# A change to a kernel

A Trainium2 kernel in Tile. Each change is traced through the code before it is run; then its result is given, and at the end why.

## The inputs

From the reference program:

~~~python
kernel_name = 'mk_pixart_seq_d1_seqx_r2_67aa4b'
~~~

The reference program's inputs, by name, type and shape:

~~~text
x: float32 [16, 1024, 512]
ctx_1024: float32 [16, 64, 512]
cond_1024: float32 [16, 512]
L0_xcond_Wq: float32 [512, 512]
L0_xcond_bq: float32 [512]
L0_xcond_Wkv: float32 [512, 1024]
L0_xcond_bkv: float32 [1024]
L0_xcond_Wp: float32 [512, 512]
L0_xcond_bp: float32 [512]
L0_xcond_Wss_q: float32 [512, 1024]
L0_xcond_bss_q: float32 [1024]
L0_xcond_Wss_kv: float32 [512, 1024]
L0_xcond_bss_kv: float32 [1024]
~~~

## The kernel

This version passes the check below. Parts that the changes do not touch are left out, as marked.

~~~python
import math
from contextlib import ExitStack
import concourse.bass as bass
import concourse.tile as tile
from concourse import mybir
from concourse._compat import with_exitstack
from concourse.masks import make_identity
F32 = mybir.dt.float32
AF = mybir.ActivationFunctionType
ALU = mybir.AluOpType
AX = mybir.AxisListType
PSUM = bass.MemoryType.PSUM
# ... lines 13 to 32 left out
):
# ... lines 34 to 39 left out
    HPC = P // DH
    TB = 512
    NT = TB // P
    BPB = LQ // TB
    NB = B * BPB
# ... lines 45 to 52 left out
    big = ctx.enter_context(tc.tile_pool(name="big", bufs=1))
# ... lines 54 to 96 left out
    def load_residual(i):
        tag = "r" if i < NB - 1 else "x"
# ... lines 99 to 121 left out
        at = 0
# ... lines 123 to 131 left out
        at = j * H + m * half
# ... lines 133 to 147 left out
    def load_projection(again=False):
        src = w_p.rearrange("(c p) o -> p c o", p=P)
        if again:
# ... lines 151 to 472 left out
        w, at = w_p_sb if v == 7 else w_q_sb, HO + k % 2 * P
# ... lines 474 to 484 left out
    def feature_quarters(i, v, eng=nc.gpsimd):
        tt, x, t = eng.tensor_tensor, feature_quarter(i, v), t_quarters
        tt(t[:, 0:2], x[:, 1, 0:2, :], x[:, 0:2, 0, :], ALU.subtract)
        tt(t[:, 2], x[:, 1, 1, :], t[:, 0], ALU.subtract)
        tt(t[:, 3], x[:, 0, 1, :], t[:, 2], ALU.subtract)
# ... lines 490 to 548 left out
    for g, at in GROUPS.items():
# ... lines 550 to 606 left out
    def paired(i):
        return i < NB - 2
    s_tiles, m_tiles = {}, {}
    s_banks = {}
    def score_products(i, z):
# ... lines 612 to 625 left out
        if i < NB - 1:
# ... lines 627 to 639 left out
    def copied(i, z, e):
        nc.scalar.copy(s_tiles[i, z][:, 2 * e : 2 * e + 2, :], s_banks[i, z][e])
    def scores(i, z, crossed=False):
        score_products(i, z)
        maximum(i, z, 0)
        copied(i, z, 1 if crossed else 0)
        maximum(i, z, 1)
        copied(i, z, 0 if crossed else 1)
# ... lines 648 to 658 left out
    def maxima(i):
        m = small.tile([P, HPC * NJ], F32, tag="m", name=f"m_{i}", bufs=2)
        both(m, m_tiles.pop(i), ALU.max)
        mb_tiles[i] = spread(i, m, f"mb_{i}", other=i == NB - 1)
# ... lines 663 to 665 left out
    def lowered(i, e):
        rs = slice(2 * e, 2 * e + 2)
        nc.vector.tensor_tensor(
            s_tiles[i, 1][:, rs, :], s_banks[i, 1][e], mb_tiles[i][:, rs, :], ALU.subtract
        )
    def subtract_half(i, z, e):
        rs = slice(2 * e, 2 * e + 2)
        s = s_tiles[i, z][:, rs, :]
        nc.gpsimd.tensor_tensor(s, s, mb_tiles[i][:, rs, :], ALU.subtract)
    l_tiles = {}
    raw_tiles = {}
    def weights(i, z):
        s = p = s_tiles[i, z]
        if z == 1 and paired(i):
            raw_tiles[i] = s
            p = s_tiles[i, z] = big.tile([P, HPC, TB], F32, tag="big3", name=f"p_{i}")
        nc.scalar.activation(p, s, AF.Exp, scale=SCALE)
    def swapped(i):
        for g in range(2):
            at = 64 * g
            nc.sync.dma_start(s_tiles[i, 1][at : at + 32], s_tiles[i, 0][at + 32 : at + 64])
    def exchanged(i, k):
        s0, s1 = s_tiles[i, 0], s_tiles[i, 1]
        if k == 0:
            raw_tiles[i] = big.tile([P, HPC, TB], F32, tag="big3", name=f"p_{i}")
        t = raw_tiles[i]
        for g in range(2):
            lo, hi = slice(64 * g, 64 * g + 32), slice(64 * g + 32, 64 * g + 64)
            dst, src = ((t[lo], s0[hi]), (t[hi], s1[hi]), (s0[hi], s1[lo]))[k]
            nc.sync.dma_start(dst, src)
        if k == 2:
            s_tiles[i, 1] = raw_tiles.pop(i)
    def weights_whole(i, z):
        nc.scalar.activation(s_tiles[i, z], s_tiles[i, z], AF.Exp, scale=SCALE)
    def again(i, g):
        at = 64 * g
        nc.scalar.activation(
            s_tiles[i, 0][at + 32 : at + 64], raw_tiles[i][at : at + 32], AF.Exp, scale=SCALE
        )
        if g == 1:
            raw_tiles.pop(i)
# ... lines 707 to 717 left out
    def inverse(i):
# ... lines 719 to 721 left out
        vb_tiles[i] = spread(i, v, f"vb_{i}", other=i == NB - 1)
# ... lines 723 to 727 left out
    def total(i):
        if 0 < i < NB - 2:
# ... lines 730 to 747 left out
    def inverse_rows(i):
        lt = lt_tiles.pop(i)
        nc.vector.reciprocal(lt, lt)
        v = small.tile([P, NC, NJ], F32, tag="vr", name=f"vr_{i}", bufs=1)
        d = dram.tile([NC, 32, HPC, NJ], F32, tag="lt", name=f"ltd_{i}")
        nc.sync.dma_start(d.rearrange("c a r j -> (c a) r j"), lt)
        for r in range(HPC):
            nc.sync.dma_start(v[32 * r : 32 * r + 32], d[:, :, r, :].rearrange("c a j -> a c j"))
        vt_rows[i] = v
    def reciprocal_rows(i):
        lt = lt_tiles.pop(i)
        v = small.tile([P, 2, 32], F32, tag="vr", name=f"vr_{i}", bufs=1)
        d = dram.tile([2, P, 32], F32, tag="lt", name=f"ltd_{i}")
        flat = lt.rearrange("p r j -> p (r j)")
        nc.vector.reciprocal(flat, flat)
        nc.vector.transpose(v.rearrange("p k a -> p (k a)"), flat)
        nc.sync.dma_start(d.rearrange("k x a -> x k a"), v)
        vt_rows[i] = d
    def read_rows(i, rs=range(HPC)):
        if rs[0] == 0:
            vb_tiles[i] = qpool.tile([P, NC, TB], F32, tag="vb", name=f"vb_{i}", bufs=1)
        for r in rs:
            src = vt_rows[i][r // 2].rearrange("(c k j) a -> k c (j a)", c=NC, k=2)
            src = src[r % 2 : r % 2 + 1].to_broadcast([32, NC, TB])
            nc.sync.dma_start(vb_tiles[i][32 * r : 32 * r + 32], src)
        if rs[-1] == HPC - 1:
            vt_rows.pop(i)
    def spread_rows(i, cs=range(NC)):
        n = len(cs)
        v = vt_rows[i][:, cs[0] : cs[-1] + 1, :].rearrange("p c j -> p (c j)")
        if cs[0] == 0:
            vb_tiles[i] = qpool.tile([P, NC, TB], F32, tag="vb", name=f"vb_{i}", bufs=1)
        nc.vector.transpose(
            vb_tiles[i][:, cs[0] : cs[-1] + 1, :].rearrange("p c q -> p (c q)"),
            v.unsqueeze(2).to_broadcast([P, n * NJ, 32]),
        )
        if cs[-1] == NC - 1:
            vt_rows.pop(i)
    def divided(i, es=None):
# ... lines 787 to 790 left out
        if es[0] == 0:
            pool, tag = (big, "big2") if i == NB - 2 else (opool, "ot")
# ... lines 793 to 837 left out
    def mixed(i, es=(0, 1)):
        if es[0] == 0:
            if i == NB - 2:
# ... lines 841 to 882 left out
    def acc_bank(i, n):
        if i == NB - 1 and n == 2:
            return 4
        return (2 if n in (1, 6, 5, 3) else 3) - (2 if i in (NB - 3, NB - 1) else 0)
    z_halves = []
    def biased(i, k):
        b = b_first if k == 2 else b_diff
        if i == NB - 1 and k == 2:
            pair = ps_s.tile([P, 2, TB], F32, tag="s", name=f"pp_{i}_0b")
            z_halves.append(bank(f"pp_{i}_0", 0))
            z_halves.append(pair[:, 0, :])
            acc[4] = pair[:, 1, :]
            for h in z_halves:
                nc.scalar.copy(h[:, :HO], b)
            return
        k = acc_bank(i, 1 if k == 2 else 7)
        acc[k] = bank(f"pp_{i}_{k}", k)
        b = b.unsqueeze(1).to_broadcast([P, 2, HO])
        nc.scalar.copy(acc[k].rearrange("p (t h) -> p t h", t=2), b)
# ... lines 902 to 925 left out
    def product(i, n):
        rows, cols = {
            1: (lambda: half_rows(i, 0, 0), lambda: half_weights(0, 0)),
            2: (lambda: half_rows(i, 0, 1), lambda: half_weights(1, 0)),
            3: (lambda: half_rows(i, 1, 1), lambda: wt[0][:, 3]),
            4: (lambda: half_rows(i, 0, 1), lambda: half_weights(1, 1)),
            5: (lambda: s1_tiles[i], lambda: wt[0][:, 0]),
            6: (lambda: s2_tiles[i], lambda: wt[0][:, 1]),
            7: (lambda: half_rows(i, 1, 0), lambda: wt[0][:, 2]),
        }[n]
        rows, cols = rows(), cols()
        k = acc_bank(i, n)
        if n == 2 and (i, 2) not in seeded and k < 4:
            acc[k] = bank(f"pp_{i}_{n}", k)
        for t in range(2):
            for c in range(HC):
                if i == NB - 1 and n in (1, 6, 5, 3):
                    to = z_halves[t][:, :HO]
                else:
                    to = acc[k][:, t * HO : (t + 1) * HO]
                nc.tensor.matmul(
                    to,
                    lhsT=rows[:, c, t * P : (t + 1) * P],
                    rhs=cols[:, c, :],
                    start=n == 2 and (i, 2) not in seeded and t == 0 and c == 0,
                    stop=c == HC - 1,
                    skip_group_check=True,
                )
# ... lines 954 to 967 left out
    def inner_weight_sums(v):
        w = lambda m, c: inner_weight(v, m, c)
        s = lambda k: inner_sum(v, k)
        tt = nc.gpsimd.tensor_tensor
        if v == 7:
            seventh_sums.append(const.tile([P, P], F32, tag="ident", name="seventh_sums"))
        tt(s(0), w(1, 0), w(1, 1), ALU.add)
        tt(s(1), s(0), w(0, 0), ALU.subtract)
        tt(s(2), w(0, 0), w(1, 0), ALU.subtract)
        tt(s(3), w(0, 1), s(1), ALU.subtract)
        if v == 1:
            b = const.tile([P, HO], F32, tag="first", name="first_bias")
            nc.gpsimd.tensor_copy(b[:, :P], b_first[:, :P])
            tt(b[:, P:], b_first[:, P:], b_first[:, :P], ALU.subtract)
            inner_bias[v] = b
        else:
            tt(b_diff[:, P:], b_diff[:, P:], b_diff[:, :P], ALU.subtract)
            inner_bias[v] = b_diff
    def inner_biased(i, v):
        k = acc_bank(i, v)
        acc[k] = bank(f"pp_{i}_{k}", k)
        nc.scalar.copy(acc[k][:, :HO], inner_bias[v])
        nc.scalar.copy(acc[k][:, HO:], zero.to_broadcast([P, HO]))
# ... lines 991 to 994 left out
    def inner_quarters(i, v, eng=nc.gpsimd):
        if v == 1:
            t = opool.tile([P, 4, P], F32, tag="s2", name=f"first_{i}")
        else:
            t = rpool.tile([P, HPC * TB], F32, tag="spread", name=f"seventh_{i}")
            t = t[:, : 4 * P].rearrange("p (k n) -> p k n", k=4)
        inner_tiles[i, v] = t
        x, tt = inner_rows(i, v), eng.tensor_tensor
        tt(t[:, 0:2], x[:, 1, 0:2, :], x[:, 0:2, 0, :], ALU.subtract)
        tt(t[:, 2], x[:, 1, 1, :], t[:, 0], ALU.subtract)
        tt(t[:, 3], x[:, 0, 1, :], t[:, 2], ALU.subtract)
    def inner_products(i, v, first):
        w = lambda m, c: inner_weight(v, m, c)
        s = lambda k: inner_sum(v, k)
        t, x = inner_tiles[i, v], inner_rows(i, v)
        if first:
            todo = (
                (0, w(0, 0), x[:, 0, 0, :]),
                (2, s(0), t[:, 0]),
                (1, s(2), t[:, 1]),
                (3, s(1), t[:, 2]),
            )
        else:
            todo = (
                (0, w(0, 1), x[:, 0, 1, :]),
                (2, s(3), x[:, 1, 1, :]),
                (1, w(1, 1), t[:, 3]),
            )
        for q, rhs, lhsT in todo:
            nc.tensor.matmul(
                acc[acc_bank(i, v)][:, q * P : (q + 1) * P],
                lhsT=lhsT,
                rhs=rhs,
                start=False,
                stop=True,
                skip_group_check=True,
            )
    def inner_copies(i, v):
        a = acc[acc_bank(i, v)].rearrange("p (k e n) -> p k e n", k=2, e=2)
        nc.scalar.copy(inner_tiles[i, v][:, 0:2], a[:, :, 0, :])
    def inner_adds(i, v):
        a, t, tt = acc[acc_bank(i, v)], inner_tiles[i, v], nc.vector.tensor_tensor
        both_ = a[:, P : 3 * P].rearrange("p (k n) -> p k n", k=2)
        tt(t[:, 2], a[:, 3 * P :], t[:, 0], ALU.add)
        tt(both_, both_, t[:, 2:3].to_broadcast([P, 2, P]), ALU.add)
        tt(a[:, 3 * P :], a[:, P : 2 * P], t[:, 1], ALU.add)
    def added(i, n):
# ... lines 1042 to 1044 left out
        if i < NB - 1 or n not in (1, 6, 5, 3):
            a = acc[k].rearrange("p (t h) -> p t h", t=2)
        if i == NB - 1:
# ... lines 1048 to 1258 left out
    copied(0, 0, 1)
# ... lines 1260 to 1263 left out
    copied(0, 0, 0)
# ... lines 1265 to 1282 left out
    copied(0, 1, 0)
# ... lines 1284 to 1296 left out
    copied(0, 1, 1)
# ... lines 1298 to 1313 left out
    weights(0, 0)
# ... lines 1315 to 1318 left out
    weights(0, 1)
# ... lines 1320 to 1340 left out
    swapped(0)
# ... lines 1342 to 1347 left out
    copied(1, 0, 1)
    copied(1, 0, 0)
    maximum(1, 0, 1)
    context_product('B', 'v', 6)
    again(0, 0)
# ... lines 1353 to 1355 left out
    inverse_rows(0)
# ... lines 1357 to 1364 left out
    again(0, 1)
# ... lines 1366 to 1368 left out
    copied(1, 1, 1)
    context_out('B', 'v', 5)
    copied(1, 1, 0)
# ... lines 1372 to 1397 left out
    weights(1, 0)
    query_product(2, 7)
    spread_rows(0)
# ... lines 1401 to 1408 left out
    query_product(2, 3)
    feature_sums(3, nc.gpsimd, (0,))
    turn(4, (1,))
    row_sums(0, 0)
    weights(1, 1)
    total(1)
    swapped(1)
    biased(0, 2)
    query_added(2, 4)
    feature_sums(3, nc.gpsimd, (1,))
    query_out(2, 3)
    q_stats(5, (3,))
    hidden(4, (3,))
    q_scale(5)
    turn(4, (2,))
    product(0, 1)
    added(0, 1)
    score_products(2, 0)
    copied(2, 0, 0)
    feature_sums(3, nc.gpsimd, (2,))
    maximum(2, 0, 1)
    copied(2, 0, 1)
    hidden(5, (2,))
    product(0, 2)
    query_product(3, 1)
    query_seed(3)
    maximum(2, 0, 0)
    score_products(2, 1)
    query_product(3, 6)
    turn(4, (3,))
    load_x(6)
    row_total(1)
    added(0, 2)
    query_product(3, 2)
    move(4, ks=(0,))
    again(1, 0)
    inverse_rows(1)
    weight_sums()
    move(4, ks=(1,))
    move(4, ks=(2,))
    biased(0, 3)
    maximum(2, 1, 1)
    maximum(2, 1, 0)
    maxima(2)
    product(0, 7)
    move(4, ks=(3,))
    row_sums(0, 1)
    product(0, 6)
    again(1, 1)
    hidden(5, (0,))
    subtract(2, zs=(0,))
    added(0, 7)
    product(0, 4)
    hidden(5, (1,))
    added(0, 6)
    q_stats(6, (0,))
    query_out(3, 2)
    query_out(3, 6)
    product(0, 5)
    q_stats(6, (1,))
    q_stats(6, (2,))
    q_stats(6, (3,))
    added(0, 5)
    feature_sums(3, nc.gpsimd, (3,))
    spread_rows(1)
    copied(2, 1, 1)
    copied(2, 1, 0)
    mix(1)
    product(0, 3)
    added(0, 4)
    subtract(2, zs=(1,))
    weights(2, 0)
    added(0, 3)
    divided(1)
    row_sums(1, 0)
    turn(5, (0,))
    turn(5, (1,))
    turn(5, (2,))
    hidden(5, (3,))
    query_product(3, 7)
# ... lines 1489 to 1495 stand in the diff
    scale_features(4, (2,))
    turn(5, (3,))
    load_x(7)
    added(1, 1)
    scale_features(4, (0,))
    scale_features(4, (1,))
    scale_features(4, (3,))
    product(1, 2)
    total(2)
# ... lines 1505 to 1513 stand in the diff
    row_total(2)
    move(5, ks=(0,))
    row_sums(1, 1)
    query_out(3, 3)
    feature_sums(4, nc.gpsimd, (1,))
    q_scale(6)
    feature_sums(4, nc.gpsimd, (2,))
    weight_quarter_sums(7)
# ... lines 1522 to 1532 stand in the diff
    for i in range(3, NB - 2):
        a, b, n, f = (i - 1, i - 2, i + 1, i + 2)
        score_products(i, 0)
        maximum(i, 0, 0)
        quarter_products(n, 1, True)
        product(b, 6)
        copied(i, 0, 1)
        maximum(i, 0, 1)
        quarter_copies(n, 1)
        copied(i, 0, 0)
        score_products(i, 1)
        quarter_adds(n, 1)
# ... lines 1545 to 1560 stand in the diff
        subtract(i, zs=(0,))
        if i + 4 < NB:
            q_stats_two(i + 4, (0,))
        if i + 4 < NB:
            q_stats_two(i + 4, (1,))
        quarter_copies(n, 7)
        added(b, 5)
        product(b, 4)
# ... lines 1569 to 1574 stand in the diff
        if i < NB - 3:
            hidden(i + 3, (1,))
        added(b, 3)
        mix(a)
        if i < NB - 3:
            hidden(i + 3, (0,))
        query_product(n, 5)
        if i < NB - 3:
# ... lines 1583 to 1588 stand in the diff
        scale_features(f, (3,))
        if i < NB - 3:
            turn(i + 3, (0,))
        inner_biased(a, 1)
        if i < NB - 3:
            turn(i + 3, (1,))
        inner_products(a, 1, True)
        inner_copies(a, 1)
# ... lines 1597 to 1603 stand in the diff
        output_seed(a)
        product(a, 2)
# ... lines 1606 to 1619 stand in the diff
        if i + 3 < NB:
            move(i + 3, ks=(1,))
        row_sum(a, 2)
        if i + 4 < NB:
            q_stats(i + 4, (2,))
        scale_features(f, (2,))
        if i + 3 < NB:
            move(i + 3, ks=(2,))
        if i + 4 < NB:
            q_stats(i + 4, (3,))
# ... lines 1630 to 1636 stand in the diff
        if i + 4 < NB:
            q_square_mean(i + 4, range(2))
        if i + 4 < NB:
# ... lines 1640 to 1660 stand in the diff
    score_products(y, 0)
    maximum(y, 0, 0)
    quarter_products(z, 1, True)
    product(y - 2, 6)
    copied(y, 0, 1)
    maximum(y, 0, 1)
    quarter_copies(z, 1)
    copied(y, 0, 0)
    score_products(y, 1)
    quarter_adds(z, 1)
    quarter_products(z, 1, False)
    added(y - 2, 6)
    feature_quarters(z, 7)
    query_seed(z)
# ... lines 1675 to 1680 stand in the diff
    query_product(z, 2)
    query_out(z, 2)
    query_product(z, 6)
    added(y - 2, 7)
    quarter_products(z, 7, True)
    query_out(z, 6)
    subtract(y, zs=(0,))
    quarter_copies(z, 7)
    added(y - 2, 5)
    product(y - 2, 4)
    product(y - 2, 3)
    quarter_adds(z, 7)
    quarter_products(z, 7, False)
    added(y - 2, 4)
    added(y - 2, 3)
    query_product(z, 5)
    query_out(z, 7)
    weights(y, 0)
    query_product(z, 4)
    weights(y, 1)
    query_added(z, 5)
    total(y)
# ... lines 1703 to 1708 stand in the diff
    inner_quarters(y - 1, 1)
    row_sum(y - 1, 0)
    inner_biased(y - 1, 1)
    score_products(z, 0)
    inner_products(y - 1, 1, True)
    inner_copies(y - 1, 1)
    inner_adds(y - 1, 1)
    maximum(z, 0, 0)
    copied(z, 0, 1)
    copied(z, 0, 0)
    maximum(z, 0, 1)
    inner_products(y - 1, 1, False)
    output_seed(y - 1)
    score_products(z, 1)
    maximum(z, 1, 0)
    maximum(z, 1, 1)
    copied(z, 1, 1)
    maxima(z)
    copied(z, 1, 0)
    product(y - 1, 2)
# ... lines 1729 to 1754 stand in the diff
    added(y - 1, 7)
    added(y - 1, 5)
    row_sum(y, 0)
    weights(z, 1)
    sums(z, 1)
    halves_total(z)
    inverse_rows(z)
    inner_biased(y, 1)
    product(y - 1, 4)
    inner_products(y, 1, True)
    inner_copies(y, 1)
    inner_adds(y, 1)
    product(y - 1, 3)
    added(y - 1, 4)
    inner_products(y, 1, False)
    added(y - 1, 3)
    output_seed(y)
    load_projection(again=True)
    row_sum(y, 1)
    row_sum(y, 2)
    spread_rows(z, (0, 1))
    spread_rows(z, (2, 3))
    mix(z)
    divided(z, (0,))
    divided(z, (1,))
# ... lines 1780 to 1797 stand in the diff
    product(y, 4)
    product(z, 2)
    row_sum(z, 2, nc.vector)
    added(z, 1)
    product(y, 3)
# ... lines 1803 to 1816 stand in the diff
    product(z, 4)
    added(z, 5)
    product(z, 3)
    added(z, 4)
    added(z, 3)
_INS = [
    "x",
    "ctx_1024",
    "cond_1024",
    "L0_xcond_Wq",
    "L0_xcond_bq",
    "L0_xcond_Wkv",
    "L0_xcond_bkv",
    "L0_xcond_Wp",
    "L0_xcond_bp",
    "L0_xcond_Wss_q",
    "L0_xcond_bss_q",
    "L0_xcond_Wss_kv",
    "L0_xcond_bss_kv",
]
_OUTS = [((16, 1024, 512), "float32")]
def kernel(**inputs):
    import numpy as _np
    import concourse.bacc as _bacc
    import concourse.tile as _tile
    from concourse import mybir as _mybir
    from concourse.bass_utils import run_bass_kernel_spmd as _run
    nc = _bacc.Bacc("TRN2", target_bir_lowering=False, num_devices=1)
    arrays, args = {}, []
    for name in _INS:
        a = _np.ascontiguousarray(inputs[name])
        arrays[f"in_{name}_dram"] = a
        args.append(nc.dram_tensor(f"in_{name}_dram", a.shape, _mybir.dt.from_np(a.dtype), kind="ExternalInput").ap())
    for i, (shape, dtype) in enumerate(_OUTS):
        dt = _mybir.dt.from_np(_np.dtype(dtype))
        args.append(nc.dram_tensor(f"out_{i}_dram", shape, dt, kind="ExternalOutput").ap())
    with _tile.TileContext(nc) as tc:
        cross_attention_block(tc, *args)
    r = _run(nc, [arrays], core_ids=[0])
    return r.results[0]["out_0_dram"]
~~~

## The check

Each version is built for the chip and then run in the instruction-level simulator with its race detector on. The run must end, and the outputs must be finite and agree with the reference within bounds. A version can fail by a data race, a semaphore race, a deadlock, NaN or inf, wrong values, a read of memory that it has not written, or a refusal by the build. The simulator fills memory that was never written with NaN and refuses most reads of bytes that still belong to an earlier tile. Tile gives a tile its slot at its first write; tiles of one tag take their slots in the order in which the code first writes them, while other ready work may be reordered; a deadlock over slots is found when the kernel is built.

## Change 1, to the kernel above

~~~diff
--- before.py
+++ after.py
@@ -1489,7 +1489,7 @@
     query_out(3, 7)
     query_product(3, 5)
     query_added(3, 5)
-    weights_whole(2, 1)
+    weights(2, 1)
     query_product(3, 4)
     biased(1, 2)
     product(1, 1)
@@ -1505,9 +1505,7 @@
     feature_quarters(4, 1)
     query_product(3, 3)
     query_added(3, 4)
-    exchanged(2, 0)
-    exchanged(2, 1)
-    exchanged(2, 2)
+    swapped(2)
     added(1, 2)
     feature_sums(4, nc.gpsimd, (0,))
     biased(1, 3)
@@ -1522,11 +1520,8 @@
     inner_weight_sums(1)
     move(5, ks=(1,))
     product(1, 7)
-    inner_weight_sums(7)
     move(5, ks=(2,))
-    reciprocal_rows(2)
-    read_rows(2, (0, 1))
-    read_rows(2, (2, 3))
+    inverse_rows(2)
     feature_sums(4, nc.gpsimd, (3,))
     move(5, ks=(3,))
     load_residual(2)
@@ -1545,16 +1540,18 @@
         quarter_products(n, 1, False)
         added(b, 6)
         feature_quarters(n, 7)
+        again(a, 0)
         query_seed(n)
+        again(a, 1)
         product(b, 5)
         maximum(i, 1, 1)
         maximum(i, 1, 0)
         maxima(i)
         lowered(i, 0)
-        lowered(i, 1)
         query_product(n, 2)
         query_out(n, 2)
         query_product(n, 6)
+        copied(i, 1, 1)
         added(b, 7)
         quarter_products(n, 7, True)
         query_out(n, 6)
@@ -1569,6 +1566,7 @@
         product(b, 3)
         quarter_adds(n, 7)
         quarter_products(n, 7, False)
+        spread_rows(a)
         added(b, 4)
         if i < NB - 3:
             hidden(i + 3, (3,))
@@ -1583,6 +1581,7 @@
             hidden(i + 3, (2,))
         divided(a, (0,))
         query_out(n, 7)
+        subtract_half(i, 1, 1)
         divided(a, (1,))
         inner_quarters(a, 1)
         row_sum(a, 0)
@@ -1597,7 +1596,7 @@
         inner_adds(a, 1)
         weights(i, 0)
         query_product(n, 4)
-        weights_whole(i, 1)
+        weights(i, 1)
         if i < NB - 3:
             turn(i + 3, (2,))
         inner_products(a, 1, False)
@@ -1606,14 +1605,11 @@
         if i < NB - 3:
             turn(i + 3, (3,))
         row_sum(a, 1)
-        inner_quarters(a, 7)
         query_added(n, 5)
         total(i)
         if i + 3 < NB and i < NB - 5:
             load_x(i + 5)
-        exchanged(i, 0)
-        exchanged(i, 1)
-        exchanged(i, 2)
+        swapped(i)
         query_product(n, 3)
         if i + 3 < NB:
             move(i + 3, ks=(0,))
@@ -1630,7 +1626,9 @@
         scale_features(f, (0,))
         added(a, 2)
         scale_features(f, (1,))
-        inner_biased(a, 7)
+        if f < NB:
+            feature_quarters(f, 1)
+        biased(a, 3)
         query_added(n, 4)
         feature_sums(f, nc.gpsimd, (0,))
         query_out(n, 3)
@@ -1640,21 +1638,14 @@
             q_scale(i + 4)
         feature_sums(f, nc.gpsimd, (1,))
         row_total(i)
-        reciprocal_rows(i)
-        read_rows(i, (0, 1))
-        read_rows(i, (2, 3))
+        inverse_rows(i)
         if i + 3 < NB:
             move(i + 3, ks=(3,))
         load_residual(i)
         row_sum(a, 3)
         feature_sums(f, nc.gpsimd, (2,))
         feature_sums(f, nc.gpsimd, (3,))
-        inner_products(a, 7, True)
-        inner_copies(a, 7)
-        inner_adds(a, 7)
-        inner_products(a, 7, False)
-        if f < NB:
-            feature_quarters(f, 1)
+        product(a, 7)
         if i == NB - 3:
             load_residual(NB - 1)
     y, z = NB - 2, NB - 1
@@ -1675,6 +1666,8 @@
     product(y - 2, 5)
     maximum(y, 1, 1)
     maximum(y, 1, 0)
+    again(y - 1, 0)
+    again(y - 1, 1)
     maxima(y)
     lowered(y, 0)
     lowered(y, 1)
@@ -1703,6 +1696,7 @@
     query_product(z, 3)
     query_added(z, 4)
     query_out(z, 3)
+    spread_rows(y - 1)
     mix(y - 1)
     divided(y - 1, (0,))
     divided(y - 1, (1,))
@@ -1729,26 +1723,21 @@
     row_sum(y - 1, 1)
     row_sum(y - 1, 2)
     row_total(y)
-    reciprocal_rows(y)
-    read_rows(y, (0, 1))
-    read_rows(y, (2, 3))
+    inverse_rows(y)
     load_residual(y)
     subtract(z, zs=(0,))
     subtract(z, zs=(1,))
     added(y - 1, 2)
-    inner_biased(y - 1, 7)
+    biased(y - 1, 3)
     row_sum(y - 1, 3)
     product(y - 1, 6)
-    inner_quarters(y - 1, 7)
-    inner_products(y - 1, 7, True)
-    inner_copies(y - 1, 7)
+    product(y - 1, 7)
     weights(z, 0)
-    inner_adds(y - 1, 7)
     added(y - 1, 6)
     sums(z, 0)
-    inner_products(y - 1, 7, False)
     product(y - 1, 5)
     mix(y)
+    spread_rows(y)
     divided(y, (0,))
     divided(y, (1,))
     inner_quarters(y, 1)
@@ -1780,18 +1769,14 @@
     product(y, 2)
     product(y, 6)
     added(y, 2)
-    inner_biased(y, 7)
+    biased(y, 3)
     row_sum(y, 3)
-    inner_quarters(y, 7)
     added(y, 6)
     product(y, 5)
-    inner_products(y, 7, True)
-    inner_copies(y, 7)
-    inner_adds(y, 7)
+    product(y, 7)
     added(y, 5)
     biased(z, 2)
-    inner_products(y, 7, False)
-    inner_biased(z, 7)
+    biased(z, 3)
     product(z, 1)
     row_sum(z, 0, nc.vector)
     added(y, 7)
@@ -1803,14 +1788,10 @@
     added(y, 4)
     product(z, 6)
     row_sum(z, 1)
-    inner_quarters(z, 7)
     added(y, 3)
-    inner_products(z, 7, True)
-    inner_copies(z, 7)
+    product(z, 7)
     added(z, 6)
     row_sum(z, 3)
-    inner_adds(z, 7)
-    inner_products(z, 7, False)
     added(z, 7)
     product(z, 5)
     added(z, 2)
~~~

### Trace

1. Hunks in order.
 - Block 2: `weights_whole(2,1)` becomes `weights(2,1)` (new tile `p_2`, tag "big3"). The three `exchanged` calls become `swapped(2)`. `inner_weight_sums(7)` goes (const tag "ident", `b_diff`). `reciprocal_rows`/`read_rows` become `inverse_rows(2)` (tags "vr", "lt").
 - Loop, first half: `again(a,0)` and `again(a,1)` are added. `lowered(i,1)` becomes `copied(i,1,1)` plus `subtract_half(i,1,1)`. `spread_rows(a)` is added (tag "vb").
 - Loop, second half: `weights(i,1)`, `swapped(i)` and `inverse_rows(i)` come in. The inner form of product 7 becomes `biased(a,3)` and `product(a,7)`. `feature_quarters(f,1)` moves earlier.
 - Tail: `again(y-1,*)`, `spread_rows(y-1)`, `inverse_rows(y)` and `spread_rows(y)` are added, and product 7 takes the plain form for y-1, y and z.

2. Do the two exchanges leave the same bytes? Let lo be partitions 64g..64g+31 and hi the next 32. In `exchanged`, t[lo]=s0[hi], t[hi]=s1[hi] and s0[hi]=s1[lo], then s1 becomes t. In the new form, `weights(i,1)` keeps the raw scores in `raw_tiles[i]` and writes exp into `p_i`. `swapped` puts s0[hi] into p[lo], and p[hi] is already s1[hi]. `again` writes exp(SCALE·raw[lo]) into s0[hi], which is the value of s1[lo]. The contents are equal.

3. Is every `again` issued once, after its swap and before its reader? `swapped(2)` stands before the loop, and at i=3, a=2 both halves come before `mix(a)`. In a middle trip, i=10, `again(9,*)` follows `swapped(9)` of trip 9. With shape (16,1024,512) and TB=512, NB is 32, so the last trip is i=29=y-1. Its `again` stands in the tail before `mix(y-1)`. Block y=30 has `paired(30)` false, is never swapped and gets no `again`. `raw_tiles.pop` therefore always finds a key. The DMA read of s0[hi] before `again` overwrites it is a WAR on tracked tiles, so Tile places the wait.

4. `total(i)` comes before `swapped(i)`, as with block 1, whose `weights(1,1)`, `total(1)`, `swapped(1)` is the same sequence. The body of `total` is left out, but its branch `0 < i < NB - 2` covers 1, 2 and the loop blocks alike.

5. Can slots of "big" deadlock? `p_i` takes "big3" at `weights(i,1)`. The previous holder `p_a` is last read by `mix(a)`, which is written earlier in the same trip. For i=2, `mix(1)` stands before `weights(2,1)`.
 The raw scores now live until `again(a,1)`, while `copied(i,0,1)` and `copied(i,0,0)` are written before it. If s(i,0) needed that slot, would there be a cycle? `again(a,*)` needs only the raw tile, s0 and the swap DMA, none of them produced by block i. Other ready work may go ahead, so there is no cycle. s(i,1) is first written by `lowered(i,0)`, after `again(a,1)`. Blocks 1 and 2 already run in this relation: `copied(2,0,0)` comes before `again(1,0)`, and `copied(2,1,1)` after `again(1,1)`. The tag choice itself is left out.

6. Second half of the z=1 scores: `copied(i,1,1)` writes rows 2:4 of s_tiles[i,1] from bank 1, and `lowered(i,0)` writes rows 0:2. `subtract_half(i,1,1)` subtracts `mb_tiles[i]` on rows 2:4, before `weights(i,1)`. Its operands are SBUF tiles, legal on GpSimd, and the PSUM read is on ScalarE. Could `subtract(i, zs=(0,))` have dropped mb? `subtract(2, zs=(0,))` is followed by `subtract(2, zs=(1,))`, which needs it again. For block 2 the `mb` tile's next rival is the following block's `maxima`. The rows are complete.

7. Reciprocal layout. Old: v[32c+f,k,a] = 1/lt[32c+a, 32k+f]; read back, vb[32r+*, c, 32j+a] = 1/lt[32c+a,r,j]. New: `inverse_rows` gives v[32r+a,c,j] = 1/lt[32c+a,r,j], and `spread_rows` transposes each 32x32 block of copies, giving vb[32r+*, c, 32j+a] = 1/lt[32c+a,r,j]. These are identical. "vr" is 4·16=64 floats against 2·32=64, so there is no growth.

8. "vr" and "vb" have one buffer each. v_i is written at the end of trip i and read by `spread_rows(a)` in trip i+1, before the next `inverse_rows`. At the end the order is `spread_rows(y-1)`, `inverse_rows(y)`, `spread_rows(y)`, `inverse_rows(z)`. Each `spread_rows` precedes its `divided`. The DRAM write and read in `inverse_rows` go through a pool tile, so they are ordered. The slot order has no crossing.

9. Product 7. `inner_weight_sums(7)` had changed `b_diff[:,P:]` in place. Its removal leaves `b_diff` as `biased(i,3)` wants it, in the form used for blocks 0 and 1. `inner_weight_sums(1)` stays and writes its bias into `first_bias`, only reading `b_first`. Are the weights `wt[0][:,2]` intact? `product(1,7)` runs after `inner_weight_sums(1)` in the passing kernel. Where `inner_sum` and the reload put their bytes is left out.

10. Bank: `biased(a,3)` uses `acc_bank(a,7)`, which is 3, or 1 for blocks 29 and 31, exactly what `inner_biased(a,7)` used, at the same place after `added(a,2)`. `start=False` onto ScalarE data needs set bits. The Trainium skill's PSUM page states that ScalarE writes leave the bits alone and that any matmul write sets them. The removed `inner_products(…,7,True)` likewise used `start=False` over all four 128-column quarters, and `product` covers the same 512 columns. The condition on earlier matmuls is unchanged.

11. For z, `k==3` skips the special branch of `biased`, and 7 is not in (1,6,5,3), so it writes acc[1] in two halves of HO=256. `added(z,7)` is partly left out, but the quarters q·P were the same columns.

12. Are the rows of product 7 final in time? The removed `inner_quarters(a,7)` read block 7's rows after only row sums 0 and 1 in the loop, and in z before `row_sum(z,3)`. The new `product(a,7)` comes after sums 0 to 3, and `product(z,7)` sits where the old inner reads were. `added(i,7)` always follows it.

13. `feature_quarters(f,1)` now stands after `scale_features` (3),(2),(0),(1), so all four are done. Before the loop, `feature_quarters(4,1)` also precedes `feature_sums(4,…,(0,))`. Its target `t_quarters` was last used by `quarter_products(n,7,False)`, earlier in the trip. f reaches 31 < NB.

14. Nothing found breaks the values or the order. The riskiest access is the longer life of the raw scores read by `again(a,*)` after block i's copies start; it is closed by `again` depending only on block a and by s(i,1) being first written after it. The residue is in unseen helper bodies (`added`, `inner_weight`, big tags). The forecast is that the version passes.

Verdict before the run: it passes the check (chance of passing: 88 in 100).

### Result

The version passed the check.

## Why change 1 passed

A near version deadlocked:

~~~text
DeadlockException: Deadlock detected!
Tile s_30_1_9185 (needed by I-9208, InstTensorTensor from kernel.py::668) is waiting for a slot of tag 'big1' of pool 'big' (bufs=1); all of that tag's slots are held by s_29_1_8953.
If the tiles on a line above must be live at the same time, raise bufs= for their tag or give some of them another tag.
  line 1834, in kernel: with _tile.TileContext(nc) as tc:
~~~

From that version to this one:

~~~diff
--- before.py
+++ after.py
@@ -1667,4 +1667,6 @@
     maximum(y, 1, 1)
     maximum(y, 1, 0)
+    again(y - 1, 0)
+    again(y - 1, 1)
     maxima(y)
     lowered(y, 0)
@@ -1695,6 +1697,4 @@
     query_added(z, 4)
     query_out(z, 3)
-    again(y - 1, 0)
-    again(y - 1, 1)
     spread_rows(y - 1)
     mix(y - 1)
~~~

The tightest place is the slot of tag `big1`. The message gives `bufs=1` and shows that `s_29_1` and `s_30_1` share it. `weights(i, 1)` keeps the raw scores of a paired block in `raw_tiles[i]`, so `s_29_1` stays in use until `again(y - 1, 1)` reads it. `s_30_1` is first written by the `nc.vector.tensor_tensor` in `lowered(y, 0)`, the instruction type that the message names.

In the passing version `again(y - 1, 0)` and `again(y - 1, 1)` stand before `lowered(y, 0)`, so the old tile's last read is written before the new tile's first write. The near version puts both after `query_out(z, 3)`, behind `lowered(y, 0)`, and the build stops there. `weights(y, 1)`, which needs `s_30_1`, then also precedes `again` among the ScalarE work. That this is what held `again` back is likely; the message does not name that link. The deciding rule comes from the message and the code: one slot, so the old tile's last read must not depend on, or be held on its engine behind, work that needs the next tile. In the loop `again(a, 1)` before `lowered(i, 0)` does the same.

On a chip. No chip run of this version is shown, and a pass in the simulator leaves that open.

The trace in hindsight. The forecast was right, and step 5 holds the fact that decides it: "s(i,1) is first written by `lowered(i,0)`, after `again(a,1)`". Two inferences are false as reasons. Step 5: "`again(a,*)` needs only the raw tile, s0 and the swap DMA, none of them produced by block i. Other ready work may go ahead, so there is no cycle." In the near version `again(y - 1, *)` has those same operands and the build deadlocks; written order protects. Step 14 repeats it: "closed by `again` depending only on block a"; only its second clause closes the risk.

The pass settles, for the simulator, the doubt about the unprinted tags of the score tiles. Steps 4, 9 and 11 rested partly on left-out bodies.

To carry over. When a change keeps a tile of a one-slot tag alive for a later reader, check at every site, the code after the loop included, that this last read is written before the first write of the next tile of that tag, or at least does not depend on, and is not held on its engine behind, work that needs that next tile. Few dependencies of the late reader are no proof that the scheduler will run it in time.
